# Edge sort: the per-column sweep loops of the vector, scalar and tensor engines, and the pool engine's column numbering

A Trainium2 kernel in raw Bass, reviewed for correctness before it was run.

## The reference

~~~python
import numpy as np
import jax
import jax.numpy as jnp
def _softmax(x, axis=-1):
    return jax.nn.softmax(x, axis=axis)
def _gelu(x):
    return jax.nn.gelu(x, approximate=True)
def _silu(x):
    return jax.nn.silu(x)
def _sigmoid(x):
    return jax.nn.sigmoid(x)
def _layernorm(x, axis=-1, eps=1e-05):
    m = jnp.mean(x, axis=axis, keepdims=True)
    v = jnp.var(x, axis=axis, keepdims=True)
    return (x - m) / jnp.sqrt(v + eps)
def _scatter_add(tgt, idx, src, axis=0):
    return tgt.at[idx].add(src)
def _segment_sum(src, seg, n):
    return jax.ops.segment_sum(src, seg, n)
kernel_name = 'mk_gnn_ffn_d1_gnn_r8_c108a9'
def setup_inputs(seed: int=0):
    np.random.seed(seed)
    _w = jnp.asarray
    def _rec_inputs():
        import jax
        import jax.numpy as jnp
        _gk = jax.random.key(seed)
        x = -0.0003713 + 1 * jax.random.normal(jax.random.fold_in(_gk, 1), (6250, 256), jnp.float32)
        _s = jax.random.randint(jax.random.fold_in(_gk, 2), (100000,), 0, 6250, jnp.int32)
        _d = jax.random.randint(jax.random.fold_in(_gk, 3), (100000,), 0, 6250, jnp.int32)
        _loop = jnp.arange(6250, dtype=jnp.int32)
        src = jnp.concatenate([_s, _d, _loop])
        dst = jnp.concatenate([_d, _s, _loop])
        _o = jnp.argsort(dst, stable=True)
        src = src[_o]
        dst = dst[_o]
        return (x, src, dst)
    x, src, dst = _rec_inputs()
    def _L0_gnn_setup():
        import jax, jax.numpy as jnp
        import numpy as np
        ALPHA = 0.2
        LN_EPS = 1e-05
        def _gat_layer(x, src, dst, W, b, a, g, beta, N, concat):
            h = x @ W.T + b
            d = W.shape[0]
            s_src = h @ a[:d]
            s_dst = h @ a[d:]
            score = s_src[src] + s_dst[dst]
            e = jnp.exp(-jax.nn.leaky_relu(score, ALPHA))
            h_prime = jax.ops.segment_sum(e[:, None] * h[dst], src, num_segments=N)
            mu = jnp.mean(h_prime, axis=-1, keepdims=True)
            var = jnp.var(h_prime, axis=-1, keepdims=True)
            h_prime = (h_prime - mu) * jax.lax.rsqrt(var + LN_EPS) * g + beta
            return jax.nn.elu(h_prime) if concat else h_prime
        key = jax.random.key(seed)
        ks = jax.random.split(key, 13)
        N, E, F, D, H = (6250, 100000, 256, 64, 8)
        S = 0.02
        inp = {'embeds': jax.random.normal(ks[0], (N, F), dtype=jnp.float32), 'W_heads': jax.random.normal(ks[1], (H, D, F), dtype=jnp.float32) * S, 'b_heads': jax.random.normal(ks[2], (H, D), dtype=jnp.float32) * S, 'a_heads': jax.random.normal(ks[3], (H, 2 * D), dtype=jnp.float32) * S, 'g_heads': jnp.ones((H, D), dtype=jnp.float32), 'beta_heads': jnp.zeros((H, D), dtype=jnp.float32), 'W_out': jax.random.normal(ks[4], (F, D * H), dtype=jnp.float32) * S, 'b_out': jax.random.normal(ks[5], (F,), dtype=jnp.float32) * S, 'a_out': jax.random.normal(ks[6], (2 * F,), dtype=jnp.float32) * S, 'g_out': jnp.ones((F,), dtype=jnp.float32), 'beta_out': jnp.zeros((F,), dtype=jnp.float32), 'edge_index': jax.random.randint(ks[7], (2, E), 0, N, dtype=jnp.int32)}
        return inp
    _L0_gnn_all = _L0_gnn_setup()
    _L0_gnn_in = {k: v for k, v in _L0_gnn_all.items() if k in ('W_heads', 'b_heads', 'a_heads', 'g_heads', 'beta_heads', 'W_out', 'b_out', 'a_out', 'g_out', 'beta_out')}
    del _L0_gnn_all
    def _L0_ffn_setup():
        import jax, jax.numpy as jnp
        import numpy as np
        NUM_EXPERTS = 8
        TOP_K = 2
        B, S, D = (8, 1024, 256)
        def _moe(tokens, router_w, w1, b1, w2, b2):
            N = tokens.shape[0]
            E = router_w.shape[0]
            logits = tokens.astype(jnp.float32) @ router_w.astype(jnp.float32).T
            probs = jax.nn.softmax(logits, axis=-1)
            rw, re = jax.lax.top_k(probs, TOP_K)
            if TOP_K > 1:
                rw = rw / jnp.maximum(rw.sum(-1, keepdims=True), 1e-12)
            rw = rw.astype(tokens.dtype)
            combine = jnp.zeros((N, E), tokens.dtype).at[jnp.arange(N)[:, None], re].set(rw)
            out = tokens
            for e in range(E):
                h = jax.nn.gelu(tokens @ w1[e] + b1[e], approximate=False)
                y = h @ w2[e] + b2[e]
                out = out + combine[:, e:e + 1] * y
            return out
        key = jax.random.key(seed)
        ks = jax.random.split(key, 4)
        scale = 1.0 / np.sqrt(D).astype(np.float32)
        return {'input_embeddings': jax.random.normal(ks[0], (B, S, D), jnp.float32), 'router_w': jax.random.normal(ks[1], (NUM_EXPERTS, D), jnp.float32) * scale, 'w1': jax.random.normal(ks[2], (NUM_EXPERTS, D, D), jnp.float32) * scale, 'b1': jnp.zeros((NUM_EXPERTS, D), jnp.float32), 'w2': jax.random.normal(ks[3], (NUM_EXPERTS, D, D), jnp.float32) * scale, 'b2': jnp.zeros((NUM_EXPERTS, D), jnp.float32)}
    _L0_ffn_all = _L0_ffn_setup()
    _L0_ffn_in = {k: v for k, v in _L0_ffn_all.items() if k in ('router_w', 'w1', 'b1', 'w2', 'b2')}
    del _L0_ffn_all
    return {'x': x, 'src': src, 'dst': dst, 'L0_gnn_W_heads': _L0_gnn_in['W_heads'], 'L0_gnn_b_heads': _L0_gnn_in['b_heads'], 'L0_gnn_a_heads': _L0_gnn_in['a_heads'], 'L0_gnn_g_heads': _L0_gnn_in['g_heads'], 'L0_gnn_beta_heads': _L0_gnn_in['beta_heads'], 'L0_gnn_W_out': _L0_gnn_in['W_out'], 'L0_gnn_b_out': _L0_gnn_in['b_out'], 'L0_gnn_a_out': _L0_gnn_in['a_out'], 'L0_gnn_g_out': _L0_gnn_in['g_out'], 'L0_gnn_beta_out': _L0_gnn_in['beta_out'], 'L0_ffn_router_w': _L0_ffn_in['router_w'], 'L0_ffn_w1': _L0_ffn_in['w1'], 'L0_ffn_b1': _L0_ffn_in['b1'], 'L0_ffn_w2': _L0_ffn_in['w2'], 'L0_ffn_b2': _L0_ffn_in['b2']}
def reference(x, src, dst, L0_gnn_W_heads, L0_gnn_b_heads, L0_gnn_a_heads, L0_gnn_g_heads, L0_gnn_beta_heads, L0_gnn_W_out, L0_gnn_b_out, L0_gnn_a_out, L0_gnn_g_out, L0_gnn_beta_out, L0_ffn_router_w, L0_ffn_w1, L0_ffn_b1, L0_ffn_w2, L0_ffn_b2):
    import jax
    import jax.numpy as jnp
    def _L0_gnn_ref(embeds, W_heads, b_heads, a_heads, g_heads, beta_heads, W_out, b_out, a_out, g_out, beta_out, edge_index):
        import jax, jax.numpy as jnp
        import numpy as np
        ALPHA = 0.2
        LN_EPS = 1e-05
        def _gat_layer(x, src, dst, W, b, a, g, beta, N, concat):
            h = x @ W.T + b
            d = W.shape[0]
            s_src = h @ a[:d]
            s_dst = h @ a[d:]
            score = s_src[src] + s_dst[dst]
            e = jnp.exp(-jax.nn.leaky_relu(score, ALPHA))
            h_prime = jax.ops.segment_sum(e[:, None] * h[dst], src, num_segments=N)
            mu = jnp.mean(h_prime, axis=-1, keepdims=True)
            var = jnp.var(h_prime, axis=-1, keepdims=True)
            h_prime = (h_prime - mu) * jax.lax.rsqrt(var + LN_EPS) * g + beta
            return jax.nn.elu(h_prime) if concat else h_prime
        N = embeds.shape[0]
        src, dst = (edge_index[0], edge_index[1])
        H = W_heads.shape[0]
        heads = [_gat_layer(embeds, src, dst, W_heads[i], b_heads[i], a_heads[i], g_heads[i], beta_heads[i], N, concat=True) for i in range(H)]
        x = jnp.concatenate(heads, axis=1)
        out = _gat_layer(x, src, dst, W_out, b_out, a_out, g_out, beta_out, N, concat=False)
        return jax.nn.elu(out)
    def _L0_ffn_ref(input_embeddings, router_w, w1, b1, w2, b2):
        import jax, jax.numpy as jnp
        import numpy as np
        NUM_EXPERTS = 8
        TOP_K = 2
        B, S, D = (8, 1024, 256)
        def _moe(tokens, router_w, w1, b1, w2, b2):
            N = tokens.shape[0]
            E = router_w.shape[0]
            logits = tokens.astype(jnp.float32) @ router_w.astype(jnp.float32).T
            probs = jax.nn.softmax(logits, axis=-1)
            rw, re = jax.lax.top_k(probs, TOP_K)
            if TOP_K > 1:
                rw = rw / jnp.maximum(rw.sum(-1, keepdims=True), 1e-12)
            rw = rw.astype(tokens.dtype)
            combine = jnp.zeros((N, E), tokens.dtype).at[jnp.arange(N)[:, None], re].set(rw)
            out = tokens
            for e in range(E):
                h = jax.nn.gelu(tokens @ w1[e] + b1[e], approximate=False)
                y = h @ w2[e] + b2[e]
                out = out + combine[:, e:e + 1] * y
            return out
        b, s, d = input_embeddings.shape
        tokens = input_embeddings.reshape(b * s, d)
        return _moe(tokens, router_w, w1, b1, w2, b2).reshape(b, s, d)
    edge_index = jnp.stack([src, dst])
    x = x + _L0_gnn_ref(_layernorm(x, axis=-1), L0_gnn_W_heads, L0_gnn_b_heads, L0_gnn_a_heads, L0_gnn_g_heads, L0_gnn_beta_heads, L0_gnn_W_out, L0_gnn_b_out, L0_gnn_a_out, L0_gnn_g_out, L0_gnn_beta_out, edge_index)
    x = x + _L0_ffn_ref(_layernorm(x, axis=-1)[None], L0_ffn_router_w, L0_ffn_w1, L0_ffn_b1, L0_ffn_w2, L0_ffn_b2)[0]
    return x
_drawn_inputs = setup_inputs
def setup_inputs(seed=0):
    import zlib
    import numpy as np
    out = dict(_drawn_inputs(seed))
    spreads = {'L0_gnn_g_heads': (1.0, 0.2),
     'L0_gnn_beta_heads': (0.0, 0.1),
     'L0_gnn_g_out': (1.0, 0.2),
     'L0_gnn_beta_out': (0.0, 0.1),
     'L0_ffn_b1': (0.0, 0.381),
     'L0_ffn_b2': (0.0, 0.1)}
    factors = {}
    for name, (base, spread) in spreads.items():
        noise = np.random.default_rng([zlib.crc32(name.encode()), seed]).standard_normal(out[name].shape)
        drawn = base * np.exp(spread * noise) if base else spread * noise
        out[name] = jnp.asarray(drawn.astype(out[name].dtype))
    for name, factor in factors.items():
        out[name] = (out[name] * factor).astype(out[name].dtype)
    return out
~~~

## The kernel before

This version passed the check below.

Parts that the change does not touch are left out, as marked.

~~~python
import concourse.bass as bass
from concourse import mybir
from contextlib import ExitStack
FP32 = mybir.dt.float32
BF16 = mybir.dt.bfloat16
FP16 = mybir.dt.float16
I32 = mybir.dt.int32
U16 = mybir.dt.uint16
U32 = mybir.dt.uint32
ALU = mybir.AluOpType
ACT = mybir.ActivationFunctionType
AX = mybir.AxisListType
P = 128
NODES = 6250
FEAT = 256
HEADS = 8
HDIM = 64
HD = HEADS * HDIM
EDGES = 206250
EXPERTS = 8
LN_EPS = 1e-5
SLOPE = 0.2
NB = max(n for n in range(1, P + 1) if NODES % n == 0)
BLOCKS = NODES // NB
CHUNK_BLOCKS = 10
CHUNKS = BLOCKS // CHUNK_BLOCKS
assert CHUNKS * CHUNK_BLOCKS == BLOCKS and CHUNK_BLOCKS % 2 == 0 and BLOCKS % 2 == 0 and BLOCKS <= 64
EP = max(p for p in range(1, P + 1) if EDGES % p == 0)
ECOLS = EDGES // EP
EVEN = 112
assert EVEN % 16 == 0 and EVEN < min(NB, EP)
PARTS = 6
PCOLS = ECOLS // PARTS
assert PARTS * PCOLS == ECOLS
PART_TILES = (EP * PCOLS + 2 * (P - 1) * BLOCKS) // P
GROUP = 4
RUN = 2
PER = GROUP // RUN
assert PER * RUN == GROUP
MOST_RUNS = (EDGES + RUN * P * BLOCKS) // (RUN * P)
MOST_TILES = MOST_RUNS * RUN
LANE_GROUPS = 2
STEPS = -(-MOST_TILES // (GROUP * LANE_GROUPS)) * GROUP * LANE_GROUPS
COLS = -(-STEPS // P) * P
RUNS = STEPS // RUN
GROUPS = STEPS // GROUP
LANE_RING = 2
LANE_CHUNKS = GROUPS // LANE_GROUPS
assert LANE_CHUNKS * LANE_GROUPS == GROUPS
PIECES = 3
SCORES_AHEAD = 4
ENTRIES = GROUPS + SCORES_AHEAD
DST_LOW = 1024
MAGIC = 1.5 * 2.0 ** 23
RUN_SHIFT = (RUN * P).bit_length() - 1
assert 1 << RUN_SHIFT == RUN * P
SUM_BANKS = 3
NOWHERES = SUM_BANKS - 1
NOWHERE = 100000.0
NO_NODE = 1000.0
HEADS_RING, OUT_RING = 6, 9
assert LANE_CHUNKS % LANE_RING == 0
EXP_SET = "natural_log_exp_and_others"
ROW1 = HD + HEADS
ROW2 = FEAT + 4
class Chain:
    def __init__(self, eng, sem, base=0):
        self.eng, self.sem, self.base, self.n = eng, sem, base, 0
    def mark(self, ins):
        ins.then_inc(self.sem, 1)
        self.n += 1
    def wait(self):
        self.eng.wait_ge(self.sem, self.base + self.n)
def hold(eng, sem, value, scratch):
    eng.wait_ge(sem, value)
    eng.sem_inc(scratch, 1)
def column(ap, width):
    return ap.unsqueeze(2).to_broadcast([ap.shape[0], ap.shape[1], width])
def middle(ap, count):
    return ap.unsqueeze(1).to_broadcast([ap.shape[0], count, ap.shape[1]])
class Beside:
    def __init__(self, *works):
        self.works = [w for w in works if w is not None]
        self.due = [next(w, None) for w in self.works]
    def upto(self, step):
        while True:
            ready = [(d, n) for n, d in enumerate(self.due) if d is not None and (step is None or d <= step)]
            if not ready:
# ... lines 89 to 91 left out
class Stage:
    def __init__(self, nc, ctx, sems, name):
        self.nc, self.ctx, self.sems, self.name = nc, ctx, sems, name
    def sb(self, name, shape, dt=FP32):
        return self.ctx.enter_context(self.nc.sbuf_tensor(f"{self.name}_{name}", shape, dt))
    def ps(self, name, shape, dt=FP32):
        return self.ctx.enter_context(self.nc.psum_tensor(f"{self.name}_{name}", shape, dt))
    def sem(self, name):
        return self.sems.enter_context(self.nc.semaphore(f"{self.name}_{name}"))
# ... lines 101 to 125 left out
def project_heads(nc, ctx, sems, k, x, w_heads, b_heads, a_heads, table1, s_src1, banks, spare):
    st = Stage(nc, ctx, sems, "proj")
    KF, OUT = FEAT // P, 2 * HEADS
    ROWS = 3
# ... lines 130 to 152 left out
    def sync():
        sp = nc.sync
        yield 0
        def load(c):
            chunk = x[c * CHUNK_BLOCKS * NB:(c + 1) * CHUNK_BLOCKS * NB, :].rearrange("(b p) f -> p b f", p=NB)
            for at in (slice(0, EVEN), slice(EVEN, NB)):
                sp.dma_start(x_raw[at, c % 2, :, :], chunk[at, :, :]).then_inc(x_loaded[c % 2], 16)
        load(0)
        load(1)
        for b in range(BLOCKS):
# ... lines 163 to 168 left out
            for at in (slice(0, EVEN), slice(EVEN, NB)):
                sp.dma_start(table1[b * NB + at.start:b * NB + at.stop, :], rows[at, b % ROWS, :]).then_inc(stored[b % ROWS], 16)
        for n in range(ROWS):
            sp.wait_ge(stored[n], 32 * len(range(n, BLOCKS, ROWS)))
    def gpsimd():
        pool = nc.gpsimd
# ... lines 175 to 180 left out
        for b in range(BLOCKS):
            yield begins(b) + 28
            pool.wait_ge(s["rows_kept"], b + 1)
            here = rows[0:NB, b % ROWS, :]
            pool.tensor_tensor(here, here, b_row[0:NB, :], ALU.add).then_inc(s["rows_made"], 1)
        pool.wait_ge(s["src_cleared"], 1)
        pool.tensor_tensor(s_src1[0:NB, :, :], s_src1[0:NB, :, :], middle(b_src[0:NB, :], BLOCKS), ALU.add)
    def vector():
# ... lines 189 to 192 left out
        for c in range(CHUNKS):
# ... lines 194 to 210 left out
            seq.wait()
            dve.scalar_tensor_tensor(bias[:, c % 2, :], mean[:, :], -0.5, scale[:, c % 2, :], ALU.mult, ALU.mult).then_inc(s["is_scaled"], 1)
    def scalar():
        act = nc.scalar
# ... lines 215 to 221 left out
        PER_COLUMN = P // HDIM
# ... lines 223 to 232 left out
        for f in range(KF):
            act.activation(w_t[:, f, :], wide_ps[:, f, :], ACT.Copy).then_inc(s["w_kept"], 1)
        act.wait_ge(s["wa_made"], 1)
        for f in range(KF):
            act.activation(wa[:, f, :], small_ps[:, f, 0:OUT], ACT.Copy)
        act.wait_ge(s["b_loaded"], 32)
        act.activation(b_src[:, :], ps_t[:, 0:HEADS], ACT.Copy)
        act.activation(b_row[:, HD:ROW1], ps_t[:, HEADS:OUT], ACT.Copy).then_inc(s["wa_kept"], 1)
        def steps():
            for c in range(CHUNKS):
# ... lines 243 to 247 left out
        for when, (what, n) in sorted(steps(), key=lambda one: one[0]):
            yield when
            if what == "spread":
                act.wait_ge(s["var_ready"], n + 1)
                act.activation(within[:, :], within[:, :], ACT.Sqrt, bias=k["eps"][0:NB, :], scale=1.0 / FEAT).then_inc(s["std_ready"], 1)
            elif what == "normal":
                c, at = n // CHUNK_BLOCKS, n % CHUNK_BLOCKS
# ... lines 255 to 257 left out
                act.activation(normed[0:NB, n % 2, :], x_raw[0:NB, c % 2, at, :], ACT.Identity, bias=bias[:, c % 2, at:at + 1],
                               scale=scale[:, c % 2, at:at + 1]).then_inc(s["is_normed"], 1)
            elif what == "turn":
                act.wait_ge(s["turned"], n + 1)
                if n >= 2:
                    act.wait_ge(s["scored"], n - 1)
                act.activation(normed_t[:, n % 2, :, :], turned_ps, ACT.Copy).then_inc(s["turn_kept"], 1)
            else:
                if n == 0:
# ... lines 267 to 271 left out
                act.activation(rows[0:NB, n % ROWS, HD:ROW1], ps_s[0:NB, HEADS:OUT], ACT.Copy)
                act.activation(s_src1[0:NB, n, :], ps_s[0:NB, 0:HEADS], ACT.Copy).then_inc(s["rows_kept"], 1)
    def tensor():
        pe = nc.tensor
# ... lines 276 to 320 left out
PART_TIME, COPY_TIME = 164, 60
# ... lines 322 to 325 left out
def sort_edges(nc, sems, k, src, dst, node_of, local_of, step_info, first_row, lane_rows, projection):
    with ExitStack() as ctx:
        st = Stage(nc, ctx, sems, "sort")
        PAIRS = BLOCKS // 2
        RANKS = 2
# ... lines 331 to 375 left out
        shift = st.sb("shift", [P, PARTS])
        shift_step = st.sb("shift_step", [P, PARTS])
        count_tiles = st.sb("count_tiles", [P, COLS])
        count_all_h = st.sb("count_all_h", [P, COLS], FP16)
        count_tiles_h = count_all_h[0:EP, 0:PART_TILES]
        ident_h = st.sb("ident_h", [P, P], FP16)
        assert COLS <= 2048 and 64 * (DST_LOW - 1) < 65536
        lanes_h = st.sb("lanes_h", [EP, P], FP16)
        SLOTS = 5
        COLUMNS = 25
        assert PCOLS % COLUMNS == 0 and COLUMNS % SLOTS == 0
        SCALED = (1, 3, 4)
        PER_TURN, SCALED_PART = COLUMNS // SLOTS * len(SCALED), PCOLS // SLOTS * len(SCALED)
        LANES_AHEAD = 5
        assert COLUMNS // SLOTS * len(SCALED) % LANES_AHEAD == 0
        plain_lane = st.sb("plain_lane", [EP, LANES_AHEAD, P], FP16)
        by_lane = st.sb("by_lane", [EP, SLOTS, 2, P], FP16)
        by_tile = st.sb("by_tile", [EP, SLOTS, PART_TILES], FP16)
        packed = st.sb("packed", [P, 2, PART_TILES], FP16)
        TB = -(-PART_TILES // P)
        packed_t = st.sb("packed_t", [P, PARTS, TB, 2, P], FP16)
        reached = st.sb("reached", [P, 2, PART_TILES])
        SWEEPS = PCOLS // COLUMNS
        EVACUATED, TURNED, TURNS_OUT = 1, 2, 4
        assert TURNS_OUT < SWEEPS and TB <= 4
        step_of = st.sb("step_of", [P, PARTS * TB])
        QUARTER = COLS // 4
        def later(row, rows, dt):
            at = member_all[:, row * 2 * COLS:(row + rows) * 2 * COLS]
            return at.bitcast(dt).rearrange("p (r s) -> p r s", r=rows)
        goes_to = later(0, 2, FP32)
        route = member_all[:, 0:2 * COLS].bitcast(FP16).rearrange("p (u s) -> p u s", u=2)
        final_i, part_i, part2_i = (later(r, 1, I32)[:, 0, :] for r in (2, 3, 4))
        flags = later(5, 2, FP32)[0:1, :, :]
        assert RUNS % NOWHERES == 0 and PER == NOWHERES
        nowhere = middle(k["iota"][0:1, BLOCKS:BLOCKS + NOWHERES], GROUPS)
        lane_t = st.sb("lane_t", [P, COLS // P, P], BF16)
        block_row = st.sb("block_row", [1, RUNS + 2])
        bank_row = part_i[0:1, 0:RUNS].bitcast(FP32)
        names = ("src_loaded dst_loaded zeroed shaped vec is_member counted totals_out placed_start ranked rank_used prefixed "
                 "numbered lane_made scaled slot_made slot_used swept packed_made packed_turned turn_out reach_made step_made "
                 "step_known route_made route_used block_known row_ready laid_out dst_used cast held_act lane_known is_keyed is_spread is_compared picked "
                 "local_made local_turned lane_kept lanes_stored")
        s = {n: st.sem(n) for n in names.split()}
        ps_a, ps_b = st.ps("ps_a", [P, 2, 512]), st.ps("ps_b", [P, 2, 512])
        ps_c, ps_d = st.ps("ps_c", [P, 2, 512]), st.ps("ps_d", [P, 2, 512])
        ps_r = [ps_b, ps_c]
        X_AT = -(-BLOCKS * PCOLS // 16) * 16
        works, kept = projection(ctx, (ps_b, ps_c, ps_a[:, 1, :], ps_a[:, 0, :], ps_d[:, 1, :]),
                                 member_all[:, X_AT:X_AT + 4 * CHUNK_BLOCKS * FEAT].bitcast(FP32))
        block = st.block()
        @block.sync
        def _(sp):
            for to, edge_ends, there in ((src_i, src, s["src_loaded"]), (dst_i, dst, s["dst_loaded"])):
                by_row = edge_ends.rearrange("(p t) -> p t", p=EP)
                for at in (slice(0, EVEN), slice(EVEN, EP)):
                    sp.dma_start(to[at, :], by_row[at, :]).then_inc(there, 16)
            Beside(works["sync"]()).upto(None)
            sp.wait_ge(s["lane_kept"], 4)
# ... lines 435 to 437 left out
        def _(pool):
# ... lines 439 to 460 left out
                                    base=-P, pattern=[[1, 2 * P]], channel_multiplier=0)
            nc.gpsimd.affine_select(out=one_each[:, :], in_=one_each[:, :], compare_op=ALU.is_gt, fill=0.0,
                                    base=BLOCKS, pattern=[[0, 1]], channel_multiplier=-1)
            nc.gpsimd.affine_select(out=run_each[:, :], in_=run_each[:, :], compare_op=ALU.is_gt, fill=0.0,
                                    base=BLOCKS, pattern=[[0, 1]], channel_multiplier=-1)
            nc.gpsimd.affine_select(out=far[:, :], in_=far[:, :], compare_op=ALU.not_equal, fill=NOWHERE,
                                    base=-BLOCKS, pattern=[[0, 1]], channel_multiplier=1).then_inc(s["shaped"], 1)
            nc.gpsimd.tensor_tensor(row_at[:, :], k["ident"][:, 0:BLOCKS], k["ident"][:, 64:64 + BLOCKS], ALU.add).then_inc(s["laid_out"], 1)
            nc.gpsimd.memset(flat_place[:, ECOLS:], 0.0).then_inc(s["laid_out"], 1)
            pool.wait_ge(s["dst_used"], 1)
            nc.gpsimd.memset(flat_place[:, 0:ECOLS], 0.0).then_inc(s["laid_out"], 1)
            extra.upto(None)
            made = 0
            for part in range(PARTS):
                if part == 0:
                    pool.wait_ge(s["lane_known"], 1)
                for n in range(PCOLS):
                    if n % SLOTS in SCALED:
                        if made >= LANES_AHEAD:
                            pool.wait_ge(s["scaled"], made - LANES_AHEAD + 1)
                        nc.gpsimd.tensor_scalar(plain_lane[:, made % LANES_AHEAD, :], lanes_h[:, :], lane[:, part * PCOLS + n:part * PCOLS + n + 1], None,
                                                ALU.is_equal).then_inc(s["lane_made"], 1)
                        made += 1
        @block.vector
        def _(dve):
            seq = Chain(dve, s["vec"])
            dve.wait_ge(s["src_loaded"], 32)
            seq.mark(nc.vector.tensor_copy(low[:, :], src_i[:, :]))
            seq.wait()
            seq.mark(nc.vector.tensor_scalar(high[:, :], low[:, :], -(NB - 1) / 2.0, 1.0 / NB, ALU.add, ALU.mult))
            seq.wait()
            seq.mark(nc.vector.tensor_scalar(high[:, :], high[:, :], MAGIC, None, ALU.add))
            seq.wait()
            seq.mark(nc.vector.tensor_scalar(key[:, :], high[:, :], -MAGIC, None, ALU.add))
            seq.wait()
            def take_targets():
                dve.wait_ge(s["dst_loaded"], 32)
                seq.mark(nc.vector.tensor_scalar(scratch_i[:, :], dst_i[:, :], 10, None, ALU.logical_shift_right))
                nc.vector.tensor_scalar(src_i[:, :], dst_i[:, :], DST_LOW - 1, None, ALU.bitwise_and).then_inc(s["dst_used"], 1)
                dve.wait_ge(s["shaped"], 1)
                nc.vector.tensor_copy(before_b[:, :], before[0:EP, :]).then_inc(s["cast"], 1)
            def numbers():
                yield ranked_at(0, 9)
# ... lines 504 to 510 left out
                yield ranked_at(0, 31)
                dve.wait_ge(s["dst_used"], 1)
                seq.mark(nc.vector.tensor_copy(low[:, :], src_i[:, :]))
                yield ranked_at(0, 37)
                nc.vector.tensor_copy(ident_h[:, :], k["ident"][:, :]).then_inc(s["cast"], 1)
            extra = Beside(numbers(), works["vector"]())
            for part in range(PARTS):
# ... lines 518 to 559 left out
                if part == 0:
                    dve.wait_ge(s["laid_out"], 3)
                for pair in range(PAIRS):
                    turn = pair + part * PAIRS
# ... lines 564 to 582 left out
            seq.wait()
            nc.vector.tensor_scalar(size_diag[:, :], k["ident"][:, :], size_key[:, :], None, ALU.mult).then_inc(s["is_keyed"], 1)
            seq.mark(nc.vector.tensor_tensor(place_i[:, :].rearrange("p (a t) -> p a t", t=PCOLS), place[:, :, 0, :], place[:, :, 1, :],
                                             ALU.add))
            dve.wait_ge(s["is_spread"], 1)
            nc.vector.tensor_scalar(is_before[:, :], ps_a[:, 1, 0:P], size_key[:, :], None, ALU.is_gt).then_inc(s["is_compared"], 1)
            seq.wait()
            seq.mark(nc.vector.tensor_scalar(scratch_i[:, :], place_i[:, :], P - 1, None, ALU.bitwise_and))
# ... lines 591 to 594 left out
            seq.wait()
            nc.vector.tensor_scalar(at_rank[:, :], k["iota"][:, 0:BLOCKS], rank_of[:, :], None, ALU.is_equal).then_inc(s["is_compared"], 1)
            seq.mark(nc.vector.tensor_scalar(place_i[:, :], place_i[:, :], 7, None, ALU.logical_shift_right))
            seq.mark(nc.vector.tensor_tensor(end_step[:, :], first_step[:, :], tiles_all[:, :], ALU.add))
            nc.vector.tensor_scalar(shift[:, :], shift[:, :], first_step[:, :], None, ALU.add).then_inc(s["counted"], 1)
            nc.vector.tensor_copy(lane[:, :], scratch_i[:, :]).then_inc(s["lane_known"], 1)
            dve.wait_ge(s["prefixed"], PARTS + 2)
            seq.mark(nc.vector.tensor_tensor(shift_step[:, :], ps_a[:, 0, 0:PARTS], far[:, :].to_broadcast([P, PARTS]), ALU.add))
# ... lines 603 to 605 left out
            nc.vector.scalar_tensor_tensor(goes_to[:, 1, :], count_tiles[:, :], end_step[:, :], goes_to[:, 0, :],
                                           ALU.is_ge, ALU.subtract).then_inc(s["counted"], 1)
            dve.wait_ge(s["picked"], 1)
            nc.vector.tensor_scalar(first_row[:, :], ps_a[0:1, 1, 0:BLOCKS], float(NB), None, ALU.mult)
            nc.vector.tensor_copy(tile[:, :], place_i[:, :]).then_inc(s["lane_known"], 1)
            dve.wait_ge(s["lane_known"], 2)
            def place_steps(part):
                dve.wait_ge(s["step_known"], part + 1)
                for t in range(TB):
                    n = part * TB + t
                    w = min(P, PART_TILES - t * P)
                    seq.mark(nc.vector.tensor_scalar(step_of[0:w, n:n + 1], ps_d[0:w, part % 2, t:t + 1], k["iota_p"][0:w, :],
                                                     float(t * P), ALU.add, ALU.add))
            for part in range(PARTS):
                nc.vector.tensor_scalar(reached[:, part % 2, :], count_tiles[:, 0:PART_TILES], first_tile[:, part:part + 1], None,
                                        ALU.is_ge).then_inc(s["reach_made"], 1)
                with dve.Fori(0, PCOLS // COLUMNS) as i:
                    for j in range(COLUMNS):
                        n = i * COLUMNS + j
                        slot = j % SLOTS
                        value_at = bass.ds(n + part * PCOLS, 1)
                        dve.wait_ge(s["slot_used"], n + part * PCOLS + 1)
                        if slot not in SCALED:
                            nc.vector.tensor_scalar(by_lane[:, slot, 0, :], lanes_h[:, :], lane[:, value_at], low[:, value_at],
                                                    ALU.is_equal, ALU.mult)
                            nc.vector.tensor_scalar(by_lane[:, slot, 1, :], lanes_h[:, :], lane[:, value_at], high[:, value_at],
                                                    ALU.is_equal, ALU.mult)
                        nc.vector.tensor_scalar(by_tile[:, slot, :], count_tiles_h[:, :], tile[:, value_at], None, ALU.is_equal)\
                            .then_inc(s["slot_made"], 1)
                if part:
                    place_steps(part - 1)
            place_steps(PARTS - 1)
            seq.wait()
            blocks = block_row[:, 1:RUNS + 1]
            last, here, turn = flags[:, 0, 0:RUNS], flags[:, 1, 0:RUNS], bank_row[:, :]
            for_flush = step_info[32:33, 0:2 * RUNS].rearrange("p (g k r) -> p g k r", k=2, r=PER)
            def for_pe(row, k, first):
                every = step_info[row:row + 1, :].rearrange("p (e k r) -> p e k r", k=3, r=PER)
                return every[:, first:first + GROUPS, k, :]
            def by_group(row):
                return row.rearrange("p (g r) -> p g r", r=PER)
# ... lines 647 to 662 left out
            def bank_numbers():
                dve.wait_ge(s["block_known"], 4)
                seq.mark(nc.vector.tensor_tensor(last, blocks, block_row[:, 2:RUNS + 2], ALU.not_equal))
                yield
# ... lines 667 to 687 left out
            for n in range(PARTS * TB):
                w = min(P, PART_TILES - n % TB * P)
                if n >= 2:
                    dve.wait_ge(s["route_used"], n - 1)
                nc.vector.tensor_scalar(route[0:w, n % 2, :], count_all_h[0:w, :], step_of[0:w, n:n + 1], None,
                                        ALU.is_equal).then_inc(s["route_made"], 1)
                if n >= 1:
                    next(numbers_of_banks, None)
                if n % 4 == 3:
                    next(numbers_of_banks, None)
            dve.wait_ge(s["route_used"], PARTS * TB)
            for _ in numbers_of_banks:
                pass
# ... lines 701 to 718 left out
        def _(act):
            nc.scalar.activation(block_row[:, :], k["iota"][0:1, 0:1].to_broadcast([1, RUNS + 2]), ACT.Copy, bias=-1.0)\
                .then_inc(s["row_ready"], 1)
            extra = Beside(works["scalar"]())
            extra.upto(0)
            act.wait_ge(s["laid_out"], 1)
            nc.scalar.activation(row_of[:, :, :], column(row_at[:, :], P), ACT.Copy).then_inc(s["row_ready"], 1)
            for part in range(PARTS):
                extra.upto(keyed_at(part, BLOCKS - 1))
                act.wait_ge(s["numbered"], part + 1)
                nc.scalar.activation(total[:, :], ps_d[:, 0, 0:PCOLS], ACT.Copy).then_inc(s["totals_out"], 1)
            extra.upto(None)
            act.wait_ge(s["step_made"], 1)
            act.wait_ge(s["row_ready"], 1)
            ids = step_info[0:1, :].rearrange("p (e k r) -> p e k r", k=3, r=PER)
            EACH = QUARTER // GROUP
            for q in range(4):
                last_steps = (ps_c, ps_d)[q // 2][:, q % 2, 0:QUARTER].rearrange("p (g r j) -> p g r j", r=PER, j=RUN)[:, :, :, RUN - 1]
                n = min(EACH, GROUPS - q * EACH)
                nc.scalar.activation(ids[:, q * EACH:q * EACH + n, 2, :], last_steps[32:33, 0:n, :], ACT.Copy)
                at = slice(1 + q * EACH * PER, 1 + (q * EACH + n) * PER)
                nc.scalar.activation(block_row[:, at].rearrange("p (g r) -> p g r", r=PER), last_steps[0:1, 0:n, :], ACT.Copy, bias=-1.0)\
                    .then_inc(s["block_known"], 1)
            def scale_columns(part, first, last):
                with act.Fori(first, last) as i:
                    for j in range(COLUMNS):
                        if j % SLOTS in SCALED:
                            here, slot = SCALED.index(j % SLOTS), j % SLOTS
                            n = j // SLOTS * len(SCALED) + here
                            hold(act, s["lane_made"], i * PER_TURN + (part * SCALED_PART + n + 1), s["held_act"])
                            hold(act, s["slot_used"], i * COLUMNS + (part * PCOLS + j + 1), s["held_act"])
                            value_at = bass.ds(i * COLUMNS + (part * PCOLS + j), 1)
                            nc.scalar.activation(by_lane[:, slot, 0, :], plain_lane[:, n % LANES_AHEAD, :], ACT.Copy, scale=low[:, value_at])
                            nc.scalar.activation(by_lane[:, slot, 1, :], plain_lane[:, n % LANES_AHEAD, :], ACT.Copy,
                                                 scale=high[:, value_at]).then_inc(s["scaled"], 1)
            def take_sums(part):
                act.wait_ge(s["swept"], part + 1)
                if part:
                    act.wait_ge(s["packed_turned"], part * TB)
                nc.scalar.activation(packed[:, 0, :], ps_a[:, part % 2, 0:PART_TILES], ACT.Copy, scale=1.0 / 16)
                nc.scalar.activation(packed[:, 1, :], ps_b[:, part % 2, 0:PART_TILES], ACT.Copy, scale=64.0).then_inc(s["packed_made"], 1)
            def take_turned(part):
                act.wait_ge(s["packed_turned"], (part + 1) * TB)
                for t in range(TB):
                    w = min(P, PART_TILES - t * P)
                    nc.scalar.activation(packed_t[0:w, part, t, :, :], ps_c[0:w, t // 2, t % 2 * 2 * P:(t % 2 + 1) * 2 * P]
                                         .rearrange("p (n l) -> p n l", l=P), ACT.Copy).then_inc(s["turn_out"], 1)
            scale_columns(0, 0, SWEEPS)
            for part in range(1, PARTS):
# ... lines 768 to 780 left out
        def _(pe):
# ... lines 782 to 786 left out
            for part in range(PARTS):
# ... lines 788 to 805 left out
                else:
                    pe.wait_ge(s["cast"], 1)
                    pe.wait_ge(s["row_ready"], 2)
                    pe.wait_ge(kept["w"], kept["KF"])
                    pe.wait_ge(kept["wa"], 1)
# ... lines 811 to 822 left out
            pe.wait_ge(kept["rows"], BLOCKS)
            pe.wait_ge(s["is_keyed"], 1)
            nc.tensor.matmul(ps_a[:, 1, 0:P], ones[:, 0:P], size_diag[:, :], start=True, stop=True).then_inc(s["is_spread"], 1)
            pe.wait_ge(s["is_compared"], 1)
            nc.tensor.matmul(ps_a[:, 0, 0:2], is_before[:, :], tiles_and_one[:, :], start=True, stop=True).then_inc(s["prefixed"], 1)
            pe.wait_ge(s["is_compared"], 2)
            nc.tensor.matmul(ps_a[0:1, 1, 0:BLOCKS], block_id[:, :], at_rank[:, :], start=True, stop=True).then_inc(s["picked"], 1)
            pe.wait_ge(s["counted"], PARTS + 1)
            nc.tensor.matmul(ps_a[:, 0, 0:PARTS], step_back[:, :], shift[:, :], start=True, stop=True)\
                .then_inc(s["prefixed"], 1)
            pe.wait_ge(s["counted"], PARTS + 2)
            for q in range(4):
                for which in range(2):
                    ins = nc.tensor.matmul((ps_c, ps_d)[q // 2][0:64, q % 2, 0:QUARTER], picks[:, which, :],
                                           goes_to[:, which, q * QUARTER:(q + 1) * QUARTER], start=which == 0, stop=which == 1)
            ins.then_inc(s["step_made"], 1)
            def sweep_columns(part, first, last):
                with pe.Fori(first, last) as i:
                    for j in range(COLUMNS):
                        slot = j % SLOTS
                        pe.wait_ge(s["slot_made"], i * COLUMNS + (part * PCOLS + j + 1))
                        if slot in SCALED:
                            pe.wait_ge(s["scaled"], i * PER_TURN + (part * SCALED_PART + j // SLOTS * len(SCALED)
                                                                    + SCALED.index(slot) + 1))
                        for number, ps in enumerate((ps_a, ps_b)):
                            ins = nc.tensor.matmul(ps[:, part % 2, 0:PART_TILES], by_lane[:, slot, number, :], by_tile[:, slot, :],
                                                   start=False, stop=False)
                        ins.then_inc(s["slot_used"], 1)
            def turn_sums(part):
                pe.wait_ge(s["packed_made"], part + 1)
                if part == 0:
                    pe.wait_ge(s["block_known"], 4)
                    pe.wait_ge(s["cast"], 2)
                for t in range(TB):
                    n = part * TB + t
                    w = min(P, PART_TILES - t * P)
                    if part and t == 0:
                        pe.wait_ge(s["turn_out"], n)
                    for number in range(2):
                        ins = nc.tensor.matmul(ps_c[0:w, t // 2, (t % 2 * 2 + number) * P:(t % 2 * 2 + number + 1) * P], packed[:, number, t * P:t * P + w],
# ... lines 863 to 865 left out
                for t in range(TB):
                    w = min(P, PART_TILES - t * P)
                    ins = nc.tensor.matmul(ps_d[0:w, part % 2, t:t + 1], reached[:, part % 2, t * P:t * P + w],
                                           shift_step[:, part:part + 1], start=True, stop=True)
                ins.then_inc(s["step_known"], 1)
            for part in range(PARTS):
                if part >= 2:
# ... lines 873 to 887 left out
            for n in range(PARTS * TB):
                w = min(P, PART_TILES - n % TB * P)
                pe.wait_ge(s["route_made"], n + 1)
                for number in range(2):
                    for q in range(4):
                        ins = nc.tensor.matmul((ps_a, ps_b)[q // 2][:, q % 2, 0:QUARTER], packed_t[0:w, n // TB, n % TB, number, :],
                                               route[0:w, n % 2, q * QUARTER:(q + 1) * QUARTER],
                                               start=n == number == 0, stop=n == PARTS * TB - 1 and number == 1)
                ins.then_inc(s["route_used"], 1)
            pe.wait_ge(s["local_made"], 1)
            for t in range(COLS // P):
# ... lines 899 to 903 left out
AHEAD = 2
LATE = 4
ADDED_LATE = 2
LATE_OUT = LATE + (ADDED_LATE + 1) * GROUP
EACH_TURN = {"zeroed": 1, "split": 4, "is_split": 1, "hot_made": GROUPS, "turn_made": GROUPS, "scored": GROUPS, "reduced": GROUPS,
             "added": GROUPS, "leaky": GROUPS, "is_weight": GROUPS, "brought": GROUPS, "ready": STEPS, "summed": RUNS, "taken": RUNS}
def aggregate_heads(nc, sems, k, s, gathered, lanes_in, table, s_src, node_of, local_of, step_info, lane_rows, sums_of, beside):
    with ExitStack() as ctx:
        st = Stage(nc, ctx, sems, "heads")
        row, width, heads = ROW1, HD, HEADS
        RING = HEADS_RING
        HOTS = 3
        TURNS = 3
        SCORE_AHEAD = SCORES_AHEAD
        TURN_AHEAD = SCORE_AHEAD + 1
# ... lines 919 to 929 left out
        SCORE_BANKS = SCORE_AHEAD - AHEAD
# ... lines 931 to 934 left out
        EACH = PIECES * heads
        SCORES_BEHIND = 1
# ... lines 937 to 951 left out
        def _(pool):
            for g in range(GROUPS):
                for j in range(GROUP):
# ... lines 955 to 957 left out
                    nc.gpsimd.indirect_dma_start(
                        out=rows[:, g % RING, j, :], out_offset=None, in_=table[:, :],
                        in_offset=bass.IndirectOffsetOnAxis(ap=node_of[:, step:step + 1], axis=0)).then_inc(gathered[g % RING], 16)
        def flush_info(g, engine):
            _, found = nc.values_load_multi_w_load_instructions(
# ... lines 963 to 969 left out
        def _(dve):
            seq = Chain(dve, s["split"])
            extra = Beside(*(work() for work in works["vector"]))
            def make_turn(g):
# ... lines 974 to 977 left out
                nc.vector.tensor_scalar(hot_t[:, g % TURNS, :],
                                        lanes[:, n % LANE_RING, part * GROUP * P:(part + 1) * GROUP * P],
                                        k["iota_p"][:, :], None, ALU.is_equal).then_inc(s["turn_made"], 1)
            def make_hot(g):
                if g >= HOTS:
# ... lines 983 to 1071 left out
        def _(pe):
# ... lines 1073 to 1077 left out
            def source_scores(g, block):
# ... lines 1079 to 1085 left out
                ins.then_inc(s["scored"], 1)
            def values(first, count):
                _, found = nc.values_load_multi_w_load_instructions(
                    step_info[0:1, first:first + count], engines=(mybir.EngineType.PE,), min_val=0,
# ... lines 1090 to 1116 left out
def aggregate_out(nc, sems, k, s, gathered, lanes_in, table, s_src, node_of, local_of, step_info, lane_rows, sums_of, beside, loads):
    with ExitStack() as ctx:
        st = Stage(nc, ctx, sems, "out")
        RING, HOTS, TURNS, BANKS = OUT_RING, 6, 10, 3
        BATCH, LEAD = 4, 6
        BATCHES = GROUPS // BATCH
        assert BATCHES * BATCH == GROUPS
        TURN_AHEAD = LEAD + BATCH
# ... lines 1125 to 1148 left out
        def _(sp):
            extra = Beside(*(work() for work in works["sync"]))
            for n in range(LANE_CHUNKS):
# ... lines 1152 to 1158 left out
                if n == LANE_RING:
                    for there, here in loads:
                        sp.dma_start(there, here).then_inc(loaded, 16)
            extra.upto(None)
            sp.wait_ge(loaded, 16 * len(loads))
        @block.gpsimd
        def _(pool):
            for g in range(GROUPS):
                for j in range(GROUP):
# ... lines 1168 to 1170 left out
                    nc.gpsimd.indirect_dma_start(
                        out=rows[:, g % RING, j, :], out_offset=None, in_=table[:, :],
                        in_offset=bass.IndirectOffsetOnAxis(ap=node_of[:, step:step + 1], axis=0)).then_inc(gathered[g % RING], 16)
        @block.vector
        def _(dve):
# ... lines 1176 to 1178 left out
            def make_turn(g):
# ... lines 1180 to 1183 left out
                nc.vector.tensor_scalar(hot_t[:, g % TURNS, :],
                                        lanes[:, n % LANE_RING, part * GROUP * P:(part + 1) * GROUP * P],
                                        k["iota_p"][:, :], None, ALU.is_equal).then_inc(s["turn_made"], 1)
            def reduce_pieces(batch):
                dve.wait_ge(s["scored"], base["scored"] + batch + 1)
# ... lines 1189 to 1305 left out
def project_out(nc, ctx, sems, k, taken, sums1, g_heads, beta_heads, w_out, b_out, a_out, first_row, table2, s_src2):
    st = Stage(nc, ctx, sems, "mid")
    OUT = FEAT + 2
    RQ, KQ = FEAT // P, HD // P
    FRONT = KQ * NB
# ... lines 1311 to 1498 left out
def experts(nc, ctx, sems, k, taken, loaded, weights_loaded, sums2, x, g_out, beta_out, router_w, w1_sb, b1, w2_sb, b2, first_row, out):
    st = Stage(nc, ctx, sems, "moe")
    KQ = FEAT // P
    PAIRS, PAIR = BLOCKS // 2, 2 * NB
    LAST_EXPERT = PAIRS * EXPERTS - 1
# ... lines 1504 to 1813 left out
def build(nc, t):
    with ExitStack() as ctx, ExitStack() as sems:
# ... lines 1816 to 1823 left out
        table1 = nc.dram_tensor("table1", [NODES, ROW1], FP32, kind="Internal").ap()
        table2 = nc.dram_tensor("table2", [NODES, ROW2], FP32, kind="Internal").ap()
        lane_rows = nc.dram_tensor("lane_rows", [COLS, P], BF16, kind="Internal").ap()
# ... lines 1827 to 1834 left out
        with ExitStack() as heads:
            sums1 = heads.enter_context(nc.sbuf_tensor("sums1", [P, (BLOCKS + NOWHERES) * HD], FP32))
# ... lines 1837 to 1850 left out
def kernel(**inputs):
# ... lines 1852 to 1856 left out
    for name, value in inputs.items():
        arrays[f"in_{name}"] = a = np.ascontiguousarray(value)
        tensors[name] = nc.dram_tensor(f"in_{name}", a.shape, mybir.dt.from_np(a.dtype), kind="ExternalInput").ap()
    tensors["out"] = nc.dram_tensor("out", (NODES, FEAT), FP32, kind="ExternalOutput").ap()
# ... lines 1861 to 1863 left out
~~~

## The change

The sweep over the edge columns in `sort_edges` ran as runtime `Fori` loops of 25 columns per trip, with register-held semaphore targets and dynamic column slices. This version unrolls those loops in Python, so each wait target and each `value_at` is a constant. One helper, `scaled_before(n)`, numbers the columns that Pool and ScalarE share. The `hold` helper and its scratch semaphore `held_act`, which served the register waits, are removed.

~~~diff
--- before.py
+++ after.py
@@ -70,11 +70,8 @@
         ins.then_inc(self.sem, 1)
         self.n += 1
     def wait(self):
         self.eng.wait_ge(self.sem, self.base + self.n)
-def hold(eng, sem, value, scratch):
-    eng.wait_ge(sem, value)
-    eng.sem_inc(scratch, 1)
 def column(ap, width):
     return ap.unsqueeze(2).to_broadcast([ap.shape[0], ap.shape[1], width])
 def middle(ap, count):
     return ap.unsqueeze(1).to_broadcast([ap.shape[0], count, ap.shape[1]])
@@ -384,11 +381,11 @@
         SLOTS = 5
         COLUMNS = 25
         assert PCOLS % COLUMNS == 0 and COLUMNS % SLOTS == 0
         SCALED = (1, 3, 4)
-        PER_TURN, SCALED_PART = COLUMNS // SLOTS * len(SCALED), PCOLS // SLOTS * len(SCALED)
         LANES_AHEAD = 5
-        assert COLUMNS // SLOTS * len(SCALED) % LANES_AHEAD == 0
+        def scaled_before(n):
+            return n // SLOTS * len(SCALED) + sum(at < n % SLOTS for at in SCALED)
         plain_lane = st.sb("plain_lane", [EP, LANES_AHEAD, P], FP16)
         by_lane = st.sb("by_lane", [EP, SLOTS, 2, P], FP16)
         by_tile = st.sb("by_tile", [EP, SLOTS, PART_TILES], FP16)
         packed = st.sb("packed", [P, 2, PART_TILES], FP16)
@@ -413,9 +410,9 @@
         block_row = st.sb("block_row", [1, RUNS + 2])
         bank_row = part_i[0:1, 0:RUNS].bitcast(FP32)
         names = ("src_loaded dst_loaded zeroed shaped vec is_member counted totals_out placed_start ranked rank_used prefixed "
                  "numbered lane_made scaled slot_made slot_used swept packed_made packed_turned turn_out reach_made step_made "
-                 "step_known route_made route_used block_known row_ready laid_out dst_used cast held_act lane_known is_keyed is_spread is_compared picked "
+                 "step_known route_made route_used block_known row_ready laid_out dst_used cast lane_known is_keyed is_spread is_compared picked "
                  "local_made local_turned lane_kept lanes_stored")
         s = {n: st.sem(n) for n in names.split()}
         ps_a, ps_b = st.ps("ps_a", [P, 2, 512]), st.ps("ps_b", [P, 2, 512])
         ps_c, ps_d = st.ps("ps_c", [P, 2, 512]), st.ps("ps_d", [P, 2, 512])
@@ -469,19 +466,18 @@
             nc.gpsimd.memset(flat_place[:, ECOLS:], 0.0).then_inc(s["laid_out"], 1)
             pool.wait_ge(s["dst_used"], 1)
             nc.gpsimd.memset(flat_place[:, 0:ECOLS], 0.0).then_inc(s["laid_out"], 1)
             extra.upto(None)
-            made = 0
             for part in range(PARTS):
                 if part == 0:
                     pool.wait_ge(s["lane_known"], 1)
-                for n in range(PCOLS):
+                for n in range(part * PCOLS, (part + 1) * PCOLS):
                     if n % SLOTS in SCALED:
+                        made = scaled_before(n)
                         if made >= LANES_AHEAD:
                             pool.wait_ge(s["scaled"], made - LANES_AHEAD + 1)
-                        nc.gpsimd.tensor_scalar(plain_lane[:, made % LANES_AHEAD, :], lanes_h[:, :], lane[:, part * PCOLS + n:part * PCOLS + n + 1], None,
-                                                ALU.is_equal).then_inc(s["lane_made"], 1)
-                        made += 1
+                        nc.gpsimd.tensor_scalar(plain_lane[:, made % LANES_AHEAD, :], lanes_h[:, :], lane[:, n:n + 1], None, ALU.is_equal)\
+                            .then_inc(s["lane_made"], 1)
         @block.vector
         def _(dve):
             seq = Chain(dve, s["vec"])
             dve.wait_ge(s["src_loaded"], 32)
@@ -618,21 +614,18 @@
                                                      float(t * P), ALU.add, ALU.add))
             for part in range(PARTS):
                 nc.vector.tensor_scalar(reached[:, part % 2, :], count_tiles[:, 0:PART_TILES], first_tile[:, part:part + 1], None,
                                         ALU.is_ge).then_inc(s["reach_made"], 1)
-                with dve.Fori(0, PCOLS // COLUMNS) as i:
-                    for j in range(COLUMNS):
-                        n = i * COLUMNS + j
-                        slot = j % SLOTS
-                        value_at = bass.ds(n + part * PCOLS, 1)
-                        dve.wait_ge(s["slot_used"], n + part * PCOLS + 1)
-                        if slot not in SCALED:
-                            nc.vector.tensor_scalar(by_lane[:, slot, 0, :], lanes_h[:, :], lane[:, value_at], low[:, value_at],
-                                                    ALU.is_equal, ALU.mult)
-                            nc.vector.tensor_scalar(by_lane[:, slot, 1, :], lanes_h[:, :], lane[:, value_at], high[:, value_at],
-                                                    ALU.is_equal, ALU.mult)
-                        nc.vector.tensor_scalar(by_tile[:, slot, :], count_tiles_h[:, :], tile[:, value_at], None, ALU.is_equal)\
-                            .then_inc(s["slot_made"], 1)
+                for n in range(part * PCOLS, (part + 1) * PCOLS):
+                    slot, value_at = n % SLOTS, slice(n, n + 1)
+                    dve.wait_ge(s["slot_used"], n + 1)
+                    if slot not in SCALED:
+                        nc.vector.tensor_scalar(by_lane[:, slot, 0, :], lanes_h[:, :], lane[:, value_at], low[:, value_at],
+                                                ALU.is_equal, ALU.mult)
+                        nc.vector.tensor_scalar(by_lane[:, slot, 1, :], lanes_h[:, :], lane[:, value_at], high[:, value_at],
+                                                ALU.is_equal, ALU.mult)
+                    nc.vector.tensor_scalar(by_tile[:, slot, :], count_tiles_h[:, :], tile[:, value_at], None, ALU.is_equal)\
+                        .then_inc(s["slot_made"], 1)
                 if part:
                     place_steps(part - 1)
             place_steps(PARTS - 1)
             seq.wait()
@@ -739,19 +732,17 @@
                 at = slice(1 + q * EACH * PER, 1 + (q * EACH + n) * PER)
                 nc.scalar.activation(block_row[:, at].rearrange("p (g r) -> p g r", r=PER), last_steps[0:1, 0:n, :], ACT.Copy, bias=-1.0)\
                     .then_inc(s["block_known"], 1)
             def scale_columns(part, first, last):
-                with act.Fori(first, last) as i:
-                    for j in range(COLUMNS):
-                        if j % SLOTS in SCALED:
-                            here, slot = SCALED.index(j % SLOTS), j % SLOTS
-                            n = j // SLOTS * len(SCALED) + here
-                            hold(act, s["lane_made"], i * PER_TURN + (part * SCALED_PART + n + 1), s["held_act"])
-                            hold(act, s["slot_used"], i * COLUMNS + (part * PCOLS + j + 1), s["held_act"])
-                            value_at = bass.ds(i * COLUMNS + (part * PCOLS + j), 1)
-                            nc.scalar.activation(by_lane[:, slot, 0, :], plain_lane[:, n % LANES_AHEAD, :], ACT.Copy, scale=low[:, value_at])
-                            nc.scalar.activation(by_lane[:, slot, 1, :], plain_lane[:, n % LANES_AHEAD, :], ACT.Copy,
-                                                 scale=high[:, value_at]).then_inc(s["scaled"], 1)
+                for n in range(part * PCOLS + first * COLUMNS, part * PCOLS + last * COLUMNS):
+                    slot, value_at = n % SLOTS, slice(n, n + 1)
+                    if slot in SCALED:
+                        made = scaled_before(n)
+                        act.wait_ge(s["lane_made"], made + 1)
+                        act.wait_ge(s["slot_used"], n + 1)
+                        nc.scalar.activation(by_lane[:, slot, 0, :], plain_lane[:, made % LANES_AHEAD, :], ACT.Copy, scale=low[:, value_at])
+                        nc.scalar.activation(by_lane[:, slot, 1, :], plain_lane[:, made % LANES_AHEAD, :], ACT.Copy,
+                                             scale=high[:, value_at]).then_inc(s["scaled"], 1)
             def take_sums(part):
                 act.wait_ge(s["swept"], part + 1)
                 if part:
                     act.wait_ge(s["packed_turned"], part * TB)
@@ -836,19 +827,17 @@
                     ins = nc.tensor.matmul((ps_c, ps_d)[q // 2][0:64, q % 2, 0:QUARTER], picks[:, which, :],
                                            goes_to[:, which, q * QUARTER:(q + 1) * QUARTER], start=which == 0, stop=which == 1)
             ins.then_inc(s["step_made"], 1)
             def sweep_columns(part, first, last):
-                with pe.Fori(first, last) as i:
-                    for j in range(COLUMNS):
-                        slot = j % SLOTS
-                        pe.wait_ge(s["slot_made"], i * COLUMNS + (part * PCOLS + j + 1))
-                        if slot in SCALED:
-                            pe.wait_ge(s["scaled"], i * PER_TURN + (part * SCALED_PART + j // SLOTS * len(SCALED)
-                                                                    + SCALED.index(slot) + 1))
-                        for number, ps in enumerate((ps_a, ps_b)):
-                            ins = nc.tensor.matmul(ps[:, part % 2, 0:PART_TILES], by_lane[:, slot, number, :], by_tile[:, slot, :],
-                                                   start=False, stop=False)
-                        ins.then_inc(s["slot_used"], 1)
+                for n in range(part * PCOLS + first * COLUMNS, part * PCOLS + last * COLUMNS):
+                    slot = n % SLOTS
+                    pe.wait_ge(s["slot_made"], n + 1)
+                    if slot in SCALED:
+                        pe.wait_ge(s["scaled"], scaled_before(n) + 1)
+                    for number, ps in enumerate((ps_a, ps_b)):
+                        ins = nc.tensor.matmul(ps[:, part % 2, 0:PART_TILES], by_lane[:, slot, number, :], by_tile[:, slot, :],
+                                               start=False, stop=False)
+                    ins.then_inc(s["slot_used"], 1)
             def turn_sums(part):
                 pe.wait_ge(s["packed_made"], part + 1)
                 if part == 0:
                     pe.wait_ge(s["block_known"], 4)
~~~

## The check

The check is the build for the chip, then a run in the instruction-level simulator with its race detector on. The run must end, and the outputs must be finite and agree with the reference within bounds. The ways it can end:

A. it passes
B. a data race: two accesses to the same memory (SBUF, PSUM or DRAM) that nothing orders, a PSUM bank conflict among them
C. a semaphore race: a wait that different increments can meet, or an increment or clear that is not ordered with a wait and can change what the wait sees
D. deadlock or hang: instructions wait on each other for ever, whether the build finds the cycle, the simulator stops, or the run times out
E. NaN or inf turns up in an output or on the way
F. wrong values: finite, but they differ from the reference by more than the check allows
G. a read of memory that was never written or still holds another tile's data, or an access out of bounds
H. the build refuses the kernel: no space, an operand or instruction that the hardware rules do not allow, or a check of the builder such as low-precision accumulation
I. the chip stops the program with an error

## The review, before the run

**Sizes.** `EP` = 125, `ECOLS` = 1650, `PCOLS` = 275, `COLUMNS` = 25, `SWEEPS` = 11, `SLOTS` = 5.

**Column numbering.** The column `n` is now absolute, so `slot = n % SLOTS` matches the old `j % SLOTS` only if 275 and 25 are multiples of 5. Both are. The range `part * PCOLS + first * COLUMNS` to `part * PCOLS + last * COLUMNS` covers the old trips `first..last`. With `last = SWEEPS` it ends at exactly 275 columns.

**`scaled_before`.**
- Residues 1, 3 and 4 give 0, 1 and 2, matching `SCALED.index`.
- For n = part·275 + i·25 + j it yields part·165 + i·15 + (j//5)·3 + index. This is the old `part * SCALED_PART + i * PER_TURN + ...`.
- The old ring index was taken within a turn. The new `made % LANES_AHEAD` agrees because 15 and 165 are multiples of 5.
- Pool's running `made` counter had the same values. For example, n = 275 + 1 gives 165, the first number of part 1.

**`plain_lane`.** Pool writes and increments `lane_made`, and ScalarE waits for `made + 1`. ScalarE's second read increments `scaled`. Pool waits for `made - LANES_AHEAD + 1`, so column made−5 has been read before its slot is overwritten. Totals are 990 increments on each semaphore, and the largest waits are 990 (`lane_made`) and 985 (`scaled`, by Pool).

**`by_lane` and `by_tile`.**
- VectorE and ScalarE both wait for `slot_used >= n + 1`, the same targets as before.
- The first five waits need an initial credit. It lies in code that is left out and unchanged, and the old waits needed the same credit.
- TensorE waits for `slot_made >= n + 1` and, on scaled slots, `scaled >= scaled_before(n) + 1`.
- `slot_used` is incremented on the second matmul of each pair, after both operands are consumed.

**Inputs read by ScalarE.** `low` and `high` come from VectorE. The order is VectorE `lane_known`, Pool's `pool.wait_ge(s["lane_known"], 1)`, `lane_made`, then ScalarE's wait. VectorE waits for `lane_known` to reach 2 before sweeping, so `lane`, `tile` and earlier vector writes are complete. No visible ordering relied on a loop boundary.

**Removal of `hold`.** This is the place that deserves the least trust. `hold` added a `sem_inc` after each wait, but no visible line ever waits on `held_act`, so it ordered nothing between engines. The two bare waits that remain before `act.activation` follow a pattern already used in the passing version: `turned` then `scored` in the projection, `step_made` then `row_ready` here. If a left-out line still called `hold`, or used `PER_TURN`, the build would fail. All visible uses are gone, and the name `held_act` fits only this loop.

**PSUM.** The sweeps write the same `ps[:, part % 2, ...]` with the same flags. `take_sums` still waits for `swept`. Reuse of `ps_d` is ordered through `reach_made`, which VectorE issues after `place_steps` of two parts earlier. Zeroing and closing of the accumulation groups are untouched.

**Semaphore races.** In the visible code `lane_made`, `scaled` and `slot_made` each have one incrementing engine, and all waits are `>=` on monotone counts.

**Deadlock.** Each engine's column order and its interleaving with `take_sums`, `take_turned` and `turn_sums` are unchanged, as are the wait targets. No new cycle appears.

**Build.** The constants `slice(n, n + 1)` give [125, 1] operands, as Pool already used for `lane`. The code adds several thousand instructions, in a kernel that already unrolls 1712 gather steps per layer. Immediate waits reach about 1650. SBUF use is unchanged and one semaphore is freed.

**Numerics.** The arithmetic, dtypes and accumulation order are the same.

A 92%, B 2%, C 1%, D 1%, E 0.5%, F 1%, G 0.5%, H 2%, I 0%.

Forecast: A

## The result

The version passed the check. It also gave the right result on a Trainium2 chip.

## Which parts matter

Each of these was run through the same check:

- the change without its part at lines 74 to 76 (from `def hold(eng, sem, value, scratch):`) of the kernel before: passed the check
- the change without its part at lines 622 to 634 (from `with dve.Fori(0, PCOLS // COLUMNS) as i:`) of the kernel before: passed the check

## Why

The sweep over edge columns keeps its order of columns on each engine. Apart from the unrolling and the dropped `hold`, only the way each engine's numbers are formed has changed, and they come out the same as before.

**Column index.** `EP` is 125, `ECOLS` is 1650 and `PCOLS` is 275. The old targets were built from `i * COLUMNS + j` plus `part * PCOLS`; the new ones use an absolute `n`. Since 275 and 25 are multiples of `SLOTS` = 5, `slot = n % SLOTS` equals the old `j % SLOTS`. The run that kept VectorE's `with dve.Fori(0, PCOLS // COLUMNS) as i:` while the other engines were unrolled passed. Old and new numbering therefore work side by side on the same semaphores and slots.

**Shared count of scaled columns.** Pool, ScalarE and TensorE all use `return n // SLOTS * len(SCALED) + sum(at < n % SLOTS for at in SCALED)`. Residues 1, 3 and 4 give 0, 1 and 2, and each part contributes 165. The last scaled column, n = 1649, gives 329·3 + 2 = 989, so ScalarE's `act.wait_ge(s["lane_made"], made + 1)` asks for 990, which is Pool's total. With `<=` in place of `<` the values would run from 1 to 990. ScalarE's last wait would then ask for 991 of 990 increments and never be met (not run).

**The `plain_lane` ring.** Pool and ScalarE both index with `made % LANES_AHEAD` from the same function. Pool's `pool.wait_ge(s["scaled"], made - LANES_AHEAD + 1)` lets it overwrite a slot only after column made−5 has been scaled. That increment sits on ScalarE's second read of the slot. Without the `+ 1`, Pool could overwrite a slot that ScalarE still reads (not run). The deleted assert made the in-turn index agree with Pool's running one; both sides now use one absolute number, so nothing needs it.

**The `by_lane` and `by_tile` slots.** Writers wait for `slot_used >= n + 1`. With an initial credit of five, column n passes once column n−5 has been consumed. That credit is not in the printed lines, but the old targets had the same value. TensorE raises `slot_used` on the second matmul of the column. The Trainium skill's page "TensorE: Matmul & The Clock Gate" says matmuls start and complete in program order, so this increment covers both reads. On scaled slots TensorE also waits with `pe.wait_ge(s["scaled"], scaled_before(n) + 1)`, so it never reads a half-made `by_lane`.

**Removing `hold`.** Each `hold` was a wait followed by `eng.sem_inc(scratch, 1)`. In the printed code no wait names `held_act`, so that increment released nobody. The two plain waits keep the same semaphores and, as numbers, the same targets. The run that kept only the `def hold` passed, but it says little, since in the printed version after the change nothing calls it.

**PSUM.** The matmuls still write `ps[:, part % 2, 0:PART_TILES]` with `start=False, stop=False`, in the same column order, so the sums and their rounding do not move.

**Not settled.** No run kept only ScalarE's or only TensorE's loop, and no run kept `hold` at its call sites. Whether the register-held waits needed that `sem_inc` is therefore unknown. How the parts interleave with `take_sums` and `turn_sums` rests partly on lines that are not printed.

## On a chip

This version gave the right result on a Trainium2 chip, so little is left open for it. In general the sweep's `start=False` matmuls depend on what PSUM holds and on its written-bits. The Trainium skill's page "PSUM — Partial Sum Buffer" says those bits persist from earlier kernels and that only a zero seed is safe either way; any zeroing here is in lines not printed, so that point rests on the skill page.

## The review in hindsight

The forecast of A was right. The deciding step was the numeric comparison: "For n = part·275 + i·25 + j it yields part·165 + i·15 + (j//5)·3 + index. This is the old `part * SCALED_PART + i * PER_TURN + ...`." It showed ScalarE's `lane_made` targets and TensorE's `scaled` targets unchanged, and the ring index was then closed with "15 and 165 are multiples of 5".

The review put least trust in the removal of `hold` and answered it from the code: "no visible line ever waits on `held_act`". The pass agrees with that. The run that restored only the `def` could not have tested it further.

The run with VectorE's loop kept supports the column mapping more directly than anything the review could cite. The review left the initial credit of `slot_used` to lines not printed, and said so, which was sound because the targets did not change.

## What to carry to other kernels

When a register loop is unrolled into constants, write out old and new index as formulas and check slot, ring index and every wait target at a part boundary and at the last column. Compare the largest wait with the total of increments. If several engines count a subset of the trips, derive the count from one shared function of the absolute index. Before dropping a scratch semaphore, look for any wait that names it.
